# A change to a kernel

A Trainium2 kernel in raw Bass. Each change is traced through the code before it is run; then its result is given, and at the end why.

## The inputs

From the reference program:

~~~python
kernel_name = 'mk_decoder_postln_d1_seqx_r2_e0f250'
~~~

The reference program's inputs, by name, type and shape:

~~~text
x: float32 [8, 512, 512]
ctx_1024: float32 [8, 512, 512]
L0_attn_decay_logit: float32 [512]
L0_attn_W: float32 [512, 512]
L0_attn_b: float32 [512]
L0_attn_conv_w: float32 [512, 1, 5]
L0_attn_conv_b: float32 [512]
L0_xattn_igate_w: float32 [8, 1536]
L0_xattn_igate_b: float32 [8]
L0_xattn_fgate_w: float32 [8, 1536]
L0_xattn_fgate_b: float32 [8]
L0_xattn_ln_scale: float32 [512]
L0_ffn_r1_w: float32 [256, 518]
L0_ffn_r1_b: float32 [256]
L0_ffn_r2_w: float32 [32, 256]
L0_ffn_w_up: float32 [32, 2048, 512]
L0_ffn_w_down: float32 [32, 512, 1024]
L0_ffn_a_up: float32 [16, 256, 512]
L0_ffn_a_down: float32 [16, 512, 128]
~~~

## The kernel

This version passes the check below. Parts that the changes do not touch are left out, as marked.

~~~python
from contextlib import ExitStack
import concourse.bass as bass
from concourse import mybir
F32 = mybir.dt.float32
BF16 = mybir.dt.bfloat16
F16 = mybir.dt.float16
I32 = mybir.dt.int32
U32 = mybir.dt.uint32
ALU = mybir.AluOpType
ACT = mybir.ActivationFunctionType
AX = mybir.AxisListType
P = 128
NB, T, D = 8, 512, 512
C = D // P
TB = T // P
NT = NB * TB
TAPS, PAD = 5, 2
NH, DH = 8, 64
NE, NG = 32, 16
RH = D // 2
RM = RH // P
# ... lines 22 to 26 left out
NSTAT = 6
GATE = 40
GROW = 72
NP = NH // 2
# ... lines 31 to 35 left out
SPARSE_SQ = 9.99999996004197e-13
# ... lines 37 to 41 left out
        self.t, self.off, self.slot = t, off, off % 2
# ... lines 43 to 60 left out
    def at(self, name, b):
        per = len(self.names)
        return self.sem, b.line(per, self.lead * per + self.index[name] + 1)
# ... lines 64 to 67 left out
    def __init__(self, arena, size, used=0):
        self.arena, self.size, self.used = arena, size, used
    def take(self, *shape, dt=F32):
        n = 1
        for s in shape:
            n *= s
        words = n if dt not in (BF16, F16) else (n + 1) // 2
        at, self.used = self.used, self.used + words + words % 2
        assert self.used <= self.size, (self.used, self.size)
        v = self.arena[:, at:at + words]
        if dt != F32:
            v = v.bitcast(dt)
        if len(shape) == 2:
            v = v.rearrange("p (a b) -> p a b", a=shape[0])
        if len(shape) == 3:
            v = v.rearrange("p (a b c) -> p a b c", a=shape[0], b=shape[1])
        return v
# ... lines 85 to 96 left out
def decoder_kernel(nc, xT_d, kT_d, v_d, decay_d, WT_d, b_d, cw_d, cb_d, wi_d, wf_d, ib_d, fb_d, ln_d,
                   r1x_d, r1s_d, r1b_d, r2_d, wup_d, wdn_d, aup_d, adn_d, out_d):
    x2_d = nc.dram_tensor("x2_rows", (NTOK + CAP, D), F32, kind="Internal").ap()
    acc_d = nc.dram_tensor("acc_rows", (NTOK + CAP, D), F32, kind="Internal").ap()
    x2_q, acc_q = (t.rearrange("n (g d) -> (n g) d", g=C) for t in (x2_d, acc_d))
    ctx = ExitStack()
    with ctx:
# ... lines 104 to 106 left out
        def steps(name, names, lead=3):
            p = Steps(sem(name), names, lead)
            every[name.split("_")[-1]].append(p)
            return p
# ... lines 111 to 117 left out
        arena = ctx.enter_context(nc.sbuf_tensor("arena", [P, ROOM], F32))
        keep_t = ctx.enter_context(nc.sbuf_tensor("keep", [P, 1684], F32))
        one = [ctx.enter_context(nc.psum_tensor(f"bank{i}", [P, 512], F32)) for i in range(4)]
        two = [ctx.enter_context(nc.psum_tensor(f"banks{i}", [P, 1024], F32)) for i in range(2)]
        bank = one + [t[:, k * 512:(k + 1) * 512] for t in two for k in range(2)]
        keep = Room(keep_t, 1684)
        ident = keep.take(P)
# ... lines 125 to 137 left out
        room = Room(arena, ROOM)
# ... lines 139 to 150 left out
        r1x = room.take(C, RH)
        r1s = room.take(RH)
        r1b = room.take(RM)
        r2 = room.take(RM, NE)
# ... lines 155 to 160 left out
        ST = [room.take(C, T) for _ in range(2)]
        cv = [room.take(C, T) for _ in range(2)]
# ... lines 163 to 167 left out
        Dm = [room.take(2 * T) for _ in range(2)]
        vw = room.take(TB - 1, NH, VW)
        St = room.take(TB - 1, NP, VW)
        x2 = [room.take(TB, D) for _ in range(2)]
# ... lines 172 to 175 left out
        stT = gpart
# ... lines 177 to 201 left out
        mv3 = room.take(TB, 2)
        rs3 = room.take(TB)
        nb3 = room.take(TB)
# ... lines 205 to 208 left out
        st6 = room.take(TB, NSTAT)
        sqr = [hg[:, 0, :], hg[:, 1, :], zeros[:, 0:D], zeros[:, D:]]
        zeros = zeros[:, 0:D]
        lg = room.take(TB, NE)
        nmx = room.take(TB)
        pr = room.take(TB, NE)
# ... lines 215 to 219 left out
        wsum = room.take(TB)
        more_w = ST[0].rearrange("p (k c) t -> p k (c t)", k=2)
        def weights(b, j):
            return more_w[:, j - 2, :] if b.off == NB - 1 and j >= 2 else Dm[j % 2]
        def scaled(b, j):
            return cv[0][:, j, 0:INT] if b.off == NB - 1 and j >= 2 else qs[j % 2]
        tab = room.take(2)[0:1, 0:1]
        Wb = bank[0:2]
        Tb = bank[2]
        Bb = bank[3]
        Sp, Pp = two
        def decay_bank(b, h):
# ... lines 232 to 237 stand in the diff
        ld_first = sem("ld_first_consts")
        ld_w = sem("ld_retention_weights")
        ld_c = sem("ld_consts")
# ... lines 241 to 248 left out
        cs_p = steps("const_pool", ["ident0", "ident"] + [f"sel{q}" for q in range(4)] +
                     [f"selF{q}" for q in range(4)] + ["up0", "up", "identh", "gsum0"] +
                     [f"gs{c}{k}" for c in range(C) for k in range(2)] + ["iota"], 0)
        re_a = steps("ret_scalar", [x for c in range(C) for x in (f"u{c}", f"cv{c}")])
        re_v = steps("ret_vector", [x for c in range(C) for x in
                                    [f"scan{c}"] + [f"tap{k}_{c}" for k in range(TAPS - 1)]])
        re_t = steps("ret_tensor", [f"w{tb}" for tb in range(TB)])
# ... lines 256 to 261 left out
        ga_a = steps("gate_scalar", ["parts", "ig", "abs", "relu", "exp", "log", "hi", "m0", "mid", "gcol", "en", "w", "F", "Fhi", "Fm", "Fmid"])
# ... lines 263 to 265 left out
        fb_t = steps("decay_tensor", [f"f{j}" for j in range(NP)])
        at_t = steps("att_tensor", [f"s{j}" for j in range(NP)])
        pv_t = steps("pv_tensor", [f"pv{j}" for j in range(NP)])
        at_a = steps("att_scalar", [f"exp{h}" for h in range(NH)])
        at_v = steps("att_vector", [f"mul{j}" for j in range(NP)])
        qs_v = steps("qscale_vector", [f"qs{j}" for j in range(NP)])
# ... lines 272 to 274 left out
        ev_v = steps("ev_vector", [x for j in range(NP) for x in (f"neg{j}", f"den{j}", f"eps{j}", f"rec{j}", f"out{j}")])
        l2_v = steps("ln2_vector", ["bn2", "aggr2", "scaled", "sum", "bn3", "aggr3"])
        l2_p = steps("ln2_pool", ["eps2", "rstd2", "eps3", "minus3", "rstd3", "shift3"])
        n3_a = steps("ln3_scalar", [f"out{tb}" for tb in range(TB)] + ["sq"])
        ro_t = steps("router_tensor", [f"x{tb}" for tb in range(TB)] + ["st", "h0", "h1", "lg"])
        ro_a = steps("router_scalar", [f"x{tb}" for tb in range(TB)] + ["st", "h0", "h1", "lg", "exp"])
        ro_v = steps("router_vector", ["extr0", "extr1", "cnt", "msq", "var", "stats"])
# ... lines 282 to 287 stand in the diff
        room2 = Room(arena, ROOM)
        wu = [room2.take(C, 2 * INTER) for _ in range(2)]
        wd = [room2.take(J, D) for _ in range(2)]
# ... lines 291 to 308 left out
        off = room2.take(1)
        slot = room2.take(2, NT)
# ... lines 311 to 393 left out
        def _(sp):
# ... lines 395 to 408 left out
            def store_x2(b):
                sp.wait_ge(*n3_a.at(f"out{TB - 1}", b))
                for rows, done in ((x2_d, st_x2), (acc_d, st_acc)):
                    dst = rows[0:NTOK].rearrange("(n a p) d -> n p a d", a=TB, p=P)[b.line(1)]
                    sp.dma_start(dst, x2[b.slot]).then_inc(done[b.slot], 16)
            def step(n, a, s, r, x1, x2):
# ... lines 415 to 420 left out
                if x2:
                    load_x(n + 2)
            for dst, src in ((a_dec, decay_d), (cw, cw_d), (cb, cb_d), (rb, b_d)):
                sp.dma_start(dst, src).then_inc(ld_first, 16)
            load_x(b0)
            sp.dma_start(WT, WT_d).then_inc(ld_w, 16)
            sp.wait_ge(*cs_v.at("misc", b0))
            for dst, src in ((wgq[:, :, 0:NH], wi_d[:, 0:C]), (wgk[:, :, 0:NH], wi_d[:, C:2 * C]),
# ... lines 429 to 431 left out
                             (r1x, r1x_d), (r1s[0:NSTAT], r1s_d), (r1b, r1b_d), (r2, r2_d)):
                sp.dma_start(dst, src).then_inc(ld_c, 16)
            load_keys(b0)
            for rows in (x2_d, acc_d):
                sp.dma_start(rows[NTOK:NTOK + P], zeros).then_inc(st_dum, 16)
                sp.dma_start(rows[NTOK + P:], zeros[0:CAP2]).then_inc(st_dum, 16)
            load_x(b0 + 1)
# ... lines 439 to 445 stand in the diff
                s = e.slot
                sp.wait_ge(*up_t.at(f"up{J - 1}", e - 2))
                sp.dma_start(wu[s], wup_d[e.line(1)]).then_inc(ld_wu[s], 16)
                sp.wait_ge(*up_t.at(f"up{J}", e - 2))
                sp.dma_start(au[s], aup_d[pair]).then_inc(ld_au[s], 16)
                sp.wait_ge(*yr_t.at("y1", e - 2))
                sp.dma_start(wd[s], wdn_d[e.line(1)]).then_inc(ld_wd[s], 16)
                sp.dma_start(ad[s], adn_d[pair]).then_inc(ld_ad[s], 16)
            for p in range(2):
                load_expert(Batch(0, p), 0)
            with sp.Fori(0, NE // 2 - 1) as i:
# ... lines 457 to 459 left out
            sp.wait_ge(st_y, 32 * (NE - 2))
            for b in range(NB):
                src = acc_d[0:NTOK].rearrange("(n a p) d -> n p a d", a=TB, p=P)[b]
                sp.dma_start(fin[b], src).then_inc(ld_f[b], 16)
            for b in range(NB):
                sp.wait_ge(*fi_a.at("out", Batch(0, b)))
                sp.dma_start(out_d[b].rearrange("(a p) d -> p a d", p=P), fin[b]).then_inc(st_f, 16)
            sp.wait_ge(st_f, 16 * NB)
            sp.wait_ge(st_r, 64)
        @block.tensor
        def _(pe):
            start(pe, "tensor")
            pe.wait_ge(ld_w, 16)
            pe.wait_ge(*cs_p.at("ident", b0))
# ... lines 474 to 500 left out
            def first_retention(b):
                for c in range(C):
                    pe.wait_ge(*re_v.at(f"tap{TAPS - 2}_{c}", b))
                    for tb, w in enumerate(first_rows):
                        rows = slice(tb * P, (tb + 1) * P)
# ... lines 506 to 509 left out
            def retention(b, tb):
# ... lines 511 to 518 left out
                rows = slice(tb * P, (tb + 1) * P)
# ... lines 520 to 580 left out
            def scores(b, j):
# ... lines 582 to 585 left out
                for tb in range(TB):
                    rows = slice(tb * P, (tb + 1) * P)
# ... lines 588 to 620 left out
            def router_in(b, before, tiles):
                for tb in tiles:
# ... lines 623 to 628 left out
                    else:
                        pe.wait_ge(*ro_a.at("lg", b - 1))
                        pe.wait_ge(*st_a.at("S0", bl))
                        pe.wait_ge(*st_v.at("S1", bl))
                    for c in range(C):
                        m = pe.transpose(w[:, c * P:(c + 1) * P], x2[b.slot][:, tb, c * P:(c + 1) * P], ident)
                    m.then_inc(ro_t(f"x{tb}"), 1)
            def router_stats(b, before):
                pe.wait_ge(*ro_v.at("stats", b))
                pe.wait_ge(*ro_p.at("l2", b))
                if before:
                    pe.wait_ge(*ga_a.at("relu", b + 2))
                else:
                    pe.wait_ge(*st_v.at("S2", bl))
                    pe.wait_ge(*ro_a.at("st", b - 1))
                for tb in range(TB):
                    m = pe.transpose(Tb[0:NSTAT, tb * P:(tb + 1) * P], st6[:, tb, :], ident)
                m.then_inc(ro_t("st"), 1)
            def router_hidden(b, k):
                pe.wait_ge(*ro_a.at(f"x{TB - 1}", b))
                for c in range(C):
                    pe.matmul(Wb[k][:, :], r1x[:, c, k * P:(k + 1) * P], x2T[:, c, :], start=(c == 0), stop=False)
            def router_hidden_stats(b):
                pe.wait_ge(*ro_a.at("st", b))
                for k in range(RM):
                    pe.matmul(Wb[k][:, :], r1s[:, k * P:(k + 1) * P], stT, start=False, stop=True)\
                        .then_inc(ro_t(f"h{k}"), 1)
            def router_logits(b):
                pe.wait_ge(*ro_a.at("h1", b))
                for tb in range(TB):
                    for k in range(RM):
# ... lines 660 to 665 stand in the diff
                broadcast_decay(b, 0)
                broadcast_max(b, 4)
                broadcast_max(b, 5)
                scores(b, 1)
                broadcast_max(b, 6)
                broadcast_max(b, 7)
                broadcast_decay(b, 1)
                scores(b, 2)
                broadcast_decay(b, 2)
                scores(b, 3)
                broadcast_decay(b, 3)
                values(b, 0)
                values(b, 1)
                values(b, 2)
                values(b, 3)
                router_in(p, False, (0, 1))
# ... lines 682 to 693 stand in the diff
                if s:
                    broadcast_max(n - 1, 2)
                if a and s:
                    retention(n, 0)
# ... lines 698 to 736 left out
                    gates_sum(n)
                if r:
                    router_hidden(n - 2, 0)
# ... lines 740 to 750 stand in the diff
                if n.off == 1:
                    values(n - 1, 3)
                if a:
# ... lines 754 to 764 left out
            pe.wait_ge(*so_v.at("save", bl))
            for half in range(2):
                for k in range(4):
                    m = pe.transpose(Wb[half][:, k * P:(k + 1) * P], sc_all[:, half * 4 + k, :], ident)
# ... lines 769 to 848 left out
        def _(act):
            start(act, "scalar")
            act.wait_ge(ld_first, 64)
            act.activation(a_dec, a_dec, ACT.Exp, scale=-1.0).then_inc(cs_a("dec"), 1)
            act.wait_ge(*cs_v.at("tap", b0))
            def inputs(b, c):
                act.wait_ge(ld_x[c], b.line(16, 16))
                if c == 0:
                    act.wait_ge(*re_t.at(f"w{TB - 1}", b - 2))
                act.activation(ST[b.slot][:, c, :], xc[:, c, :], ACT.Identity, scale=a_one[:, c:c + 1])\
                    .then_inc(re_a(f"u{c}"), 1)
                act.activation(cv[b.slot][:, c, :], xc[:, c, :], ACT.Identity, scale=cw[:, c, PAD:PAD + 1],
                               bias=cb[:, c:c + 1]).then_inc(re_a(f"cv{c}"), 1)
            def raw_rows(b, tb):
                if tb == 0:
                    act.wait_ge(*ro_t.at("h1", b - 3))
                act.wait_ge(*re_t.at(f"w{tb}", b))
                src = Wb[tb % 2][:, :] if b.off else first_rows[tb]
                act.activation(raw[:, tb, :], src, ACT.Copy).then_inc(n1_a(f"raw{tb}"), 1)
            def norm1_out(b):
                act.wait_ge(*n1_p.at("shift", b))
                act.wait_ge(*l2_v.at("sum", b - 2))
                for tb in range(TB):
                    act.activation(x1[b.slot][:, tb, :], raw[:, tb, :], ACT.Identity, scale=rs1[:, tb:tb + 1],
                                   bias=nb1[:, tb:tb + 1]).then_inc(n1_a(f"out{tb}"), 1)
            def norm3_out(b):
                act.wait_ge(*l2_p.at("shift3", b))
                act.wait_ge(*ro_v.at("stats", b - 1))
                for tb in range(TB):
                    act.activation(x2[b.slot][:, tb, :], x2[b.slot][:, tb, :], ACT.Identity, scale=rs3[:, tb:tb + 1],
                                   bias=nb3[:, tb:tb + 1], accum_out=rsum[:, tb:tb + 1]).then_inc(n3_a(f"out{tb}"), 1)
# ... lines 880 to 890 stand in the diff
                act.wait_ge(*qs_v.at(f"qs{NP - 1}", b - 2))
                for tb in tiles:
                    act.wait_ge(*qt_t.at(f"t{tb}", b))
                    act.activation(qT[b.slot][:, :, tb * P:(tb + 1) * P],
                                   Wb[tb % 2][:, :].rearrange("p (c t) -> p c t", c=C), ACT.Copy)\
                        .then_inc(qt_a(f"q{tb}"), 1)
            def gates_0(b):
                act.wait_ge(*ga_t.at("parts", b))
                act.activation(gpart, Tb[:, :], ACT.Copy).then_inc(ga_a("parts"), 1)
            def gates_1(b):
                act.wait_ge(*ga_v.at("lo", b - 1))
                act.wait_ge(*ga_t.at("gates", b))
                act.activation(g_ig, Tb[0:NH, :], ACT.Identity, bias=gbias[0:NH]).then_inc(ga_a("ig"), 1)
                act.activation(g_ab, Tb[32:GATE, :], ACT.Abs, bias=gbias[32:GATE]).then_inc(ga_a("abs"), 1)
                act.activation(g_rl, Tb[32:GATE, :], ACT.Relu, scale=-1.0, bias=nbias[32:GATE])\
                    .then_inc(ga_a("relu"), 1)
                act.wait_ge(*ga_a.at("abs", b))
                act.activation(g_ab, g_ab, ACT.Exp, scale=-1.0).then_inc(ga_a("exp"), 1)
                act.wait_ge(*ga_a.at("exp", b))
                act.activation(g_ab, g_ab, ACT.Ln, bias=1.0).then_inc(ga_a("log"), 1)
            def gates_3(b):
# ... lines 912 to 914 left out
                act.activation(bfs[b.slot][0:NH], g_m[0:NH], ACT.Copy, scale=-1.0).then_inc(ga_a("hi"), 1)
            def gates_4(b):
                act.wait_ge(*ga_v.at("r1", b))
                act.activation(g_m0[0:NH], g_r[0:NH], ACT.Copy).then_inc(ga_a("m0"), 1)
# ... lines 919 to 938 left out
            def decays(b, h):
# ... lines 940 to 950 left out
                for tb in range(TB):
                    m = act.activation(d[:, tb * P:(tb + 1) * P], w[:, tb * P:(tb + 1) * P], ACT.Exp,
                                       bias=gcol[b.slot][:, tb, h:h + 1])
                m.then_inc(at_a(f"exp{h}"), 1)
            def first_state(b):
                act.wait_ge(*st_t.at("p0", b))
                act.activation(St[:, 0].rearrange("p j w -> p (j w)"), Wb[0][:, 0:SW], ACT.Copy).then_inc(st_a("S0"), 1)
            def router_1(b, before, tiles=range(TB)):
                if tiles[0] == 0:
                    act.wait_ge(*ro_t.at("h1", b - 1))
                    if before:
                        act.wait_ge(*n1_a.at(f"out{TB - 1}", b + 2))
                for tb in tiles:
                    act.wait_ge(*ro_t.at(f"x{tb}", b))
                    act.activation(x2T[:, :, tb * P:(tb + 1) * P],
                                   Wb[tb % 2][:, :].rearrange("p (c t) -> p c t", c=C), ACT.Copy)\
                        .then_inc(ro_a(f"x{tb}"), 1)
            def router_stats(b):
                act.wait_ge(*ro_t.at("st", b))
                act.activation(stT[0:NSTAT], Tb[0:NSTAT, :], ACT.Copy).then_inc(ro_a("st"), 1)
            def router_2(b, k):
                act.wait_ge(*ro_t.at("lg", b - 1))
                act.wait_ge(*ro_t.at(f"h{k}", b))
                act.activation(hg[:, k, :], Wb[k][:, :], ACT.Gelu, bias=r1b[:, k:k + 1]).then_inc(ro_a(f"h{k}"), 1)
            def router_3(b):
                act.wait_ge(*ro_t.at("lg", b))
                act.wait_ge(*so_v.at("lsub", b - 1))
                act.activation(lg, Wb[0][:, 0:TB * NE].rearrange("p (a e) -> p a e", a=TB), ACT.Copy)\
# ... lines 979 to 984 stand in the diff
                router_4(p - 1)
                for h in range(4, NH):
                    decays(b, h)
# ... lines 988 to 1006 stand in the diff
                if x1:
                    inputs(n + 1, 0)
                if a:
# ... lines 1010 to 1033 left out
                if r and s:
                    squares(n - 2)
# ... lines 1036 to 1044 left out
                if r and not s:
                    squares(n - 2)
                if s:
                    decays(n - 1, 7)
# ... lines 1049 to 1056 stand in the diff
                        table(ACT.Gelu)
                if a:
                    gates_3(n)
                    gates_4(n)
                if r:
                    router_2(n - 2, 0)
                    router_2(n - 2, 1)
                if a:
                    gates_5(n)
# ... lines 1066 to 1073 stand in the diff
                    decays(n, 1)
                    first_state(n)
                if r and n.off != NB - 1:
                    router_4(n - 2)
# ... lines 1078 to 1081 left out
            def rows_in(e):
                act.wait_ge(*up_t.at(f"up{J}", e - 1))
                act.wait_ge(*xr_t.at("x0", e))
                act.activation(xeT[:, :, 0:P], Xb[0][:, :].rearrange("p (c t) -> p c t", c=C), ACT.Copy)\
                    .then_inc(xr_a("x0"), 1)
                act.wait_ge(*xr_t.at("x1", e))
                act.activation(xeT[:, :, P:CAP], Xb[1][:, 0:P].rearrange("p (c t) -> p c t", c=C), ACT.Copy)\
# ... lines 1089 to 1106 left out
            def normalised(first, count):
                for i in range(first, first + count):
# ... lines 1109 to 1111 left out
                    m = act.activation(fin[n][:, tb, :], fin[n][:, tb, :], ACT.Identity, scale=ln_rs[n][:, tb:tb + 1],
                                       bias=ln_nb[n][:, tb:tb + 1])
# ... lines 1114 to 1118 left out
        def _(dve):
# ... lines 1120 to 1141 left out
            def state_scan(b, c):
                st = ST[b.slot][:, c, :]
# ... lines 1144 to 1199 left out
            def head_out(b, j):
                pv = value_banks(b, j)[:, :].rearrange("p (r t) -> p r t", r=2)[:, :, 0:TB * PVN].rearrange("p r (a w) -> p r a w", a=TB)
                dve.wait_ge(*pv_t.at(f"pv{j}", b))
                if j == 0:
                    dve.wait_ge(*ga_a.at("en", b))
                    dve.wait_ge(*ro_t.at(f"x{TB - 1}", b - 2))
                    dve.wait_ge(*n3_a.at("sq", b - 2))
                    dve.wait_ge(*ro_v.at("extr1", b - 2))
                    dve.wait_ge(st_x2[b.slot], b.landed())
                    dve.wait_ge(st_acc[b.slot], b.landed())
                if j:
                    dve.wait_ge(*ev_v.at(f"out{j - 1}", b))
                else:
                    dve.wait_ge(*ev_v.at(f"out{NP - 1}", b - 1))
                floor = en[b.slot].rearrange("p a h -> p h a")[:, 2 * j:2 * j + 2, :]
                dve.scalar_tensor_tensor(den, pv[:, :, :, DH], -1.0, floor, ALU.mult, ALU.max).then_inc(ev_v(f"neg{j}"), 1)
                dve.wait_ge(*ev_v.at(f"neg{j}", b))
                dve.tensor_tensor(den, pv[:, :, :, DH], den, ALU.max).then_inc(ev_v(f"den{j}"), 1)
                dve.wait_ge(*ev_v.at(f"den{j}", b))
                dve.tensor_scalar(den, den, CELL_EPS, None, ALU.add).then_inc(ev_v(f"eps{j}"), 1)
                dve.wait_ge(*ev_v.at(f"eps{j}", b))
                dve.reciprocal(den, den).then_inc(ev_v(f"rec{j}"), 1)
                dve.wait_ge(*ev_v.at(f"rec{j}", b))
                dst = x2[b.slot].rearrange("p a (h d) -> p h a d", d=DH)[:, 2 * j:2 * j + 2]
                dve.tensor_tensor(dst, pv[:, :, :, 0:DH], den.unsqueeze(3).to_broadcast([P, 2, TB, DH]), ALU.mult)\
                    .then_inc(ev_v(f"out{j}"), 1)
            def norm2_stats(b):
                dve.wait_ge(*l2_p.at("shift3", b - 1))
                dve.wait_ge(*ev_v.at(f"out{NP - 1}", b))
                for tb in range(TB):
                    m = dve.bn_stats(bn2[:, tb, :], x2[b.slot][:, tb, :])
                m.then_inc(l2_v("bn2"), 1)
                dve.wait_ge(*l2_v.at("bn2", b))
# ... lines 1233 to 1238 stand in the diff
                m.then_inc(l2_v("scaled"), 1)
            def norm3_sum(b):
                dve.wait_ge(*l2_v.at("scaled", b))
                dve.wait_ge(*l2_p.at("rstd2", b))
                dve.wait_ge(*n1_a.at(f"out{TB - 1}", b))
                for tb in range(TB):
                    m = dve.scalar_tensor_tensor(x2[b.slot][:, tb, :], x2[b.slot][:, tb, :], rs2[:, tb:tb + 1], x1[b.slot][:, tb, :],
                                                 ALU.mult, ALU.add)
                m.then_inc(l2_v("sum"), 1)
            def norm3_stats(b):
                dve.wait_ge(*l2_v.at("sum", b))
                for tb in range(TB):
                    m = dve.bn_stats(bn3[:, tb, :], x2[b.slot][:, tb, :])
                m.then_inc(l2_v("bn3"), 1)
                dve.wait_ge(*l2_v.at("bn3", b))
                for tb in range(TB):
                    m = dve.bn_aggr(mv3[:, tb, :], bn3[:, tb, :])
                m.then_inc(l2_v("aggr3"), 1)
            def gates_2(b):
# ... lines 1258 to 1260 left out
                dve.tensor_tensor_scan(g_cs, g_rl, g_ab, 0.0, ALU.add, ALU.add).then_inc(ga_v("cum"), 1)
                dve.wait_ge(*ga_v.at("cum", b))
                dve.wait_ge(*ga_t.at("cols", b - 1))
                dve.tensor_tensor(gm[0:NH], g_ig, g_cs, ALU.add).then_inc(ga_v("g"), 1)
# ... lines 1265 to 1268 left out
            def gates_3(b):
                dve.wait_ge(*ga_a.at("hi", b))
                dve.tensor_tensor(g_r[0:NH], g_m[0:NH], bfs[b.slot][0:NH], ALU.add).then_inc(ga_v("r1"), 1)
# ... lines 1272 to 1280 left out
                dve.wait_ge(*ga_a.at("Fm", b))
                dve.tensor_tensor(Fr[b.slot][64:64 + NH], g_r[0:NH, 0:INT], Fm[0:NH], ALU.subtract).then_inc(ga_v("Flo"), 1)
            def router_sparse(b):
# ... lines 1284 to 1290 stand in the diff
                if k == 0:
                    dve.wait_ge(*n3_a.at(f"out{TB - 1}", b))
                    dve.wait_ge(*ro_t.at("st", b - 1))
                dve.tensor_reduce(st6[:, :, 2 + k], x2[b.slot], AX.X, (ALU.min, ALU.max)[k]).then_inc(ro_v(f"extr{k}"), 1)
            def router_stats(b):
                dve.wait_ge(*n3_a.at("sq", b))
                dve.wait_ge(*ro_p.at("l2", b - 1))
                dve.wait_ge(*ro_t.at("st", b - 1))
                dve.scalar_tensor_tensor(rt, rsum, 1.0 / (D * (D - 1.0)), rsum, ALU.mult, ALU.mult).then_inc(ro_v("msq"), 1)
                dve.wait_ge(*ro_v.at("msq", b))
                dve.scalar_tensor_tensor(rvar, rsq, 1.0 / (D - 1.0), rt, ALU.mult, ALU.subtract).then_inc(ro_v("var"), 1)
                dve.tensor_scalar(st6[:, :, 0], rsum, 1.0 / D, None, ALU.mult)
# ... lines 1303 to 1316 stand in the diff
                dve.wait_ge(*so_v.at("lrec", b))
                dve.tensor_tensor(pr, pr, wsum.unsqueeze(2).to_broadcast([P, TB, NE]), ALU.mult)\
                    .then_inc(so_v("prob"), 1)
                dve.wait_ge(*so_v.at("prob", b))
            def top_two(b):
                for tb in range(TB):
                    m = dve.max(top8[:, tb, :], pr[:, tb, :])
                m.then_inc(so_v("top"), 1)
                dve.wait_ge(*so_v.at("top", b))
                for tb in range(TB):
                    m = dve.max_index(at8[:, tb, :], top8[:, tb, :], pr[:, tb, :])
                m.then_inc(so_v("at"), 1)
                dve.tensor_tensor(wsum, top8[:, :, 0], top8[:, :, 1], ALU.add).then_inc(so_v("sum2"), 1)
                dve.wait_ge(*so_v.at("sum2", b))
                dve.tensor_copy(ex2, at8[:, :, 0:2])
                dve.reciprocal(wsum, wsum).then_inc(so_v("rec2"), 1)
                dve.wait_ge(*so_v.at("rec2", b))
                io = iota_e.unsqueeze(1).to_broadcast([P, TB, NE])
                dve.tensor_tensor(oh0, io, ex2[:, :, 0:1].to_broadcast([P, TB, NE]), ALU.is_equal)
                dve.tensor_tensor(oh1, io, ex2[:, :, 1:2].to_broadcast([P, TB, NE]), ALU.is_equal)
                dve.tensor_copy(tiles_of(e_all, b), ex2)
                dve.tensor_tensor(tiles_of(w_all, b), top8[:, :, 0:2], wsum.unsqueeze(2).to_broadcast([P, TB, 2]),
                                  ALU.mult).then_inc(so_v("oh"), 1)
                dve.wait_ge(*so_v.at("oh", b))
                dve.tensor_tensor(oh0, oh0, oh1, ALU.add).then_inc(so_v("ohs"), 1)
                dve.wait_ge(*so_v.at("ohs", b))
                pair = (b - b.slot).line(NE // 2)
                dve.tensor_tensor(sc_all[:, b.slot * TB:(b.slot + 1) * TB, bass.ds(pair, NE)], oh0, pr, ALU.mult)\
                    .then_inc(so_v("save"), 1)
            def tiles_of(ap, b):
# ... lines 1347 to 1359 stand in the diff
                norm3_stats(p)
# ... lines 1361 to 1394 stand in the diff
                    retained(n + 1, 0)
                    for tb in range(TB):
                        norm1_stats(n, tb)
# ... lines 1398 to 1411 left out
                if r:
                    norm3_stats(n - 2)
# ... lines 1414 to 1501 left out
            def choices(i):
# ... lines 1503 to 1529 left out
                elif i == 28:
                    last_rows = iota_s.rearrange("p (e k) -> p e k", k=2)[:, :, 1]
# ... lines 1532 to 1549 left out
            dve.tensor_scalar(off, thf, 0.0, 2.0, ALU.is_equal, ALU.mult).then_inc(se_v("off"), 1)
# ... lines 1551 to 1618 left out
            dve.scalar_tensor_tensor(tid_l, tid_l, -1.0, emp, ALU.add, ALU.add).then_inc(lf_v("rows"), 1)
# ... lines 1620 to 1642 left out
            def redone_rows():
                rows = tid_l[:, 2 * (NE - 2):]
# ... lines 1645 to 1648 left out
                dve.tensor_tensor(fx_i, fx_f, rows, ALU.add).then_inc(fq_v("rows"), 1)
# ... lines 1650 to 1692 left out
        def _(pool):
# ... lines 1694 to 1714 left out
            pool.tensor_copy(identh, ident).then_inc(cs_p("identh"), 1)
# ... lines 1716 to 1725 left out
            def power(var, rs, eps, done_eps, wait_eps, done):
                pool.tensor_scalar(rs, var, eps, None, ALU.add).then_inc(done_eps, 1)
                pool.wait_ge(*wait_eps)
                pool.tensor_tensor(rs, rs, negh, ALU.pow).then_inc(done, 1)
            def affine(mv, rs, nb, done, b, tail):
                pool.tensor_scalar(rs, mv[:, :, 1], LN_EPS, None, ALU.add).then_inc(done("eps" + tail), 1)
                pool.tensor_scalar(nb, mv[:, :, 0], -1.0, None, ALU.mult).then_inc(done("minus" + tail), 1)
                pool.wait_ge(*done.at("eps" + tail, b))
                pool.tensor_tensor(rs, rs, negh, ALU.pow).then_inc(done("rstd" + tail), 1)
                pool.wait_ge(*done.at("rstd" + tail, b))
                pool.wait_ge(*done.at("minus" + tail, b))
                pool.tensor_tensor(nb, nb, rs, ALU.mult).then_inc(done("shift" + tail), 1)
# ... lines 1738 to 1743 stand in the diff
                pool.wait_ge(*ro_p.at("clamp", b))
                pool.tensor_tensor(st6[:, :, 1], rvar, posh, ALU.pow).then_inc(ro_p("std"), 1)
                pool.tensor_tensor(st6[:, :, 4], rsq, posh, ALU.pow).then_inc(ro_p("l2"), 1)
            def gate_chunks(b):
# ... lines 1748 to 1750 left out
                pool.wait_ge(*ro_p.at("l2", b - 2))
# ... lines 1752 to 1759 left out
            def selection_tables():
                pool.wait_ge(*ga_a.at("Fmid", bl))
                pool.wait_ge(*ga_v.at("Flo", bl))
                pool.memset(blk, 0.0)
                pool.memset(low, 0.0).then_inc(se_p("blk0"), 1)
                for i, d in enumerate((0, -1, 1, -2, 2, -3, 3)):
# ... lines 1766 to 1774 left out
                pool.iota(row_at, pattern=[[P, NT]], base=0, channel_multiplier=0, allow_small_or_imprecise_dtypes=True)
                pool.iota(iota_s.rearrange("p (e k) -> p e k", k=2), pattern=[[0, NE], [P, 2]], base=NTOK + 1,
                          channel_multiplier=1, allow_small_or_imprecise_dtypes=True).then_inc(se_p("iotas"), 1)
# ... lines 1778 to 1801 stand in the diff
                pool.tensor_copy(ix[e.slot], idx_l.rearrange("p (e k) -> p e k", k=2)[:, e.line(1)]).then_inc(done, 1)
            def gather(e):
                pool.wait_ge(*xr_t.at("x1", e - 2))
# ... lines 1805 to 1807 left out
                for k, (cols, rows) in enumerate(((slice(0, D), x2_d), (slice(D, D + P), x2_q))):
                    pool.indirect_dma_start(out=xg[e.slot][:, cols], out_offset=None, in_=rows,
# ... lines 1810 to 1816 left out
            def scatter_rows(e, k):
                cols, rows = ((slice(0, D), acc_d), (slice(D, D + P), acc_q))[k]
                pool.indirect_dma_start(out=rows,
# ... lines 1820 to 1942 left out
~~~

## The check

Each version is built for the chip and then run in the instruction-level simulator with its race detector on. The run must end, and the outputs must be finite and agree with the reference within bounds. A version can fail by a data race, a semaphore race, a deadlock, NaN or inf, wrong values, a read of memory that it has not written, or a refusal by the build. The simulator fills memory that was never written with NaN and refuses most reads of bytes that still belong to an earlier tile. The race detector takes semaphore waits and drains, with what follows from them, as order. Queue order serves between TensorE's matmuls and transposes, except in the row-tile case below; on another engine it does not order a compute instruction's write after an earlier compute instruction's read, whatever the distance. It also counts as data races, when nothing orders them, two engines on one PSUM bank and 32-partition quadrant, reads included; two matmuls from different row tiles of one tiling mode into one bank and quadrant; and two Pool instructions in which different Q7 cores both read or both write the same 16 partitions, the cores being counted from each operand's start partition. A wait on an engine's compute instruction covers its earlier compute instructions. Most reads of SBUF or PSUM bytes last written under another tensor's name are refused, padding included.

## Change 1, to the kernel above

~~~diff
--- before.py
+++ after.py
@@ -232,6 +232,10 @@
             return Wb[0] if b.off == NB - 1 and h >= 2 and h % 2 else Bb
         def query_bank(b):
             return Wb[1] if b.off == NB - 1 else Bb
+        last_x2T, last_hg = ST[1], Dm[0].rearrange("p (k t) -> p k t", k=RM)
+        last_rows_in = [Sp[:, 0:T], Sp[:, T:2 * T], Pp[:, 0:T], Pp[:, T:2 * T]]
+        def square_rows(b, tb):
+            return cv[1][:, tb, :] if b.off == NB - 1 else sqr[tb]
         def value_banks(b, j):
             return Sp if b.off == NB - 1 and j % 2 else Pp
         first_rows = [Wb[0][:, :], Wb[1][:, :], Pp[:, 0:T], Pp[:, T:2 * T]]
@@ -282,6 +286,8 @@
         so_v = steps("softmax_vector", ["lmax", "lsub", "lsum", "lrec", "prob", "top", "at",
                                        "sum2", "rec2", "oh", "ohs", "save"])
         ro_p = steps("router_pool", ["clamp", "std", "l2"])
+        rl_t = steps("lastrouter_tensor", [f"x{tb}" for tb in range(TB)] + ["st", "h0", "h1", "lg"], 0)
+        rl_a = steps("lastrouter_scalar", [f"x{tb}" for tb in range(TB)] + ["st", "h0", "h1", "lg", "exp"], 0)
         b0 = Batch(0, 0)
         bl = Batch(0, NB - 1)
         xc = xT[:, :, PAD:PAD + T]
@@ -439,7 +445,7 @@
             sp.wait_ge(*cs_v.at("misc", b0))
             run_pipeline(step)
             sp.wait_ge(*so_v.at("save", bl))
-            sp.wait_ge(*ro_t.at("lg", bl))
+            sp.wait_ge(*rl_t.at("lg", b0))
             for done in st_x2 + st_acc:
                 sp.wait_ge(done, 16 * NB // 2 + 16)
             def load_expert(e, pair):
@@ -660,6 +666,35 @@
                         m = pe.matmul(Wb[0][:, tb * NE:(tb + 1) * NE], hg[:, k, tb * P:(tb + 1) * P],
                                       r2[:, k, :], start=(k == 0), stop=(k == RM - 1))
                 m.then_inc(ro_t("lg"), 1)
+            def last_router_rows(b):
+                pe.wait_ge(*ev_v.at(f"out{NP - 1}", b))
+                for tb, w in enumerate(last_rows_in):
+                    pe.wait_ge(*n3_a.at(f"out{tb}", b))
+                    for c in range(C):
+                        m = pe.transpose(w[:, c * P:(c + 1) * P], x2[b.slot][:, tb, c * P:(c + 1) * P], ident)
+                    m.then_inc(rl_t(f"x{tb}"), 1)
+            def last_hidden(k):
+                pe.wait_ge(*rl_a.at(f"x{TB - 1}", b0))
+                for c in range(C):
+                    pe.matmul(last_rows_in[k], r1x[:, c, k * P:(k + 1) * P], last_x2T[:, c, :], start=(c == 0), stop=False)
+            def last_stats(b):
+                pe.wait_ge(*ro_v.at("stats", b))
+                pe.wait_ge(*ro_p.at("l2", b))
+                for tb in range(TB):
+                    m = pe.transpose(Bb[0:NSTAT, tb * P:(tb + 1) * P], st6[:, tb, :], ident)
+                m.then_inc(rl_t("st"), 1)
+            def last_hidden_stats():
+                pe.wait_ge(*rl_a.at("st", b0))
+                for k in range(RM):
+                    pe.matmul(last_rows_in[k], r1s[:, k * P:(k + 1) * P], stT, start=False, stop=True)\
+                        .then_inc(rl_t(f"h{k}"), 1)
+            def last_logits():
+                pe.wait_ge(*rl_a.at("h1", b0))
+                for tb in range(TB):
+                    for k in range(RM):
+                        m = pe.matmul(Pp[:, tb * NE:(tb + 1) * NE], last_hg[:, k, tb * P:(tb + 1) * P],
+                                      r2[:, k, :], start=(k == 0), stop=(k == RM - 1))
+                m.then_inc(rl_t("lg"), 1)
             def last_values(b, p):
                 broadcast_max(b, 2)
                 broadcast_max(b, 3)
@@ -682,12 +717,19 @@
                 router_in(p, False, (2, 3))
                 router_hidden(p, 0)
                 router_hidden(p, 1)
+                last_router_rows(b)
                 router_stats(p, False)
                 router_hidden_stats(p)
+                last_hidden(0)
                 router_logits(p)
+                last_hidden(1)
+                last_stats(b)
+                last_hidden_stats()
+                last_logits()
             def step(n, a, s, r, x1, x2):
-                if n.off == NB:
-                    last_values(n - 1, n - 2)
+                if n.off >= NB:
+                    if n.off == NB:
+                        last_values(n - 1, n - 2)
                     return
                 if n.off == 0:
                     first_retention(n)
@@ -740,11 +782,8 @@
                 if s:
                     broadcast_decay(n - 1, 3)
                 if r:
-                    if n.off > NB:
-                        router_hidden(n - 2, 1)
                     router_stats(n - 2, a)
-                    if n.off < NB:
-                        router_hidden(n - 2, 1)
+                    router_hidden(n - 2, 1)
                     router_hidden_stats(n - 2)
                 if s:
                     values(n - 1, 2)
@@ -880,11 +919,14 @@
             def squares(b):
                 act.wait_ge(*n3_a.at(f"out{TB - 1}", b))
                 act.wait_ge(*ro_p.at("l2", b - 1))
-                act.wait_ge(*ro_t.at("lg", b - 1))
+                if b.off == NB - 1:
+                    act.wait_ge(*re_t.at(f"w{TB - 1}", b))
+                else:
+                    act.wait_ge(*ro_t.at("lg", b - 1))
                 act.wait_ge(*ro_v.at("stats", b - 1))
                 act.wait_ge(st_dum, 64)
                 for tb in range(TB):
-                    m = act.activation(sqr[tb], x2[b.slot][:, tb, :], ACT.Square,
+                    m = act.activation(square_rows(b, tb), x2[b.slot][:, tb, :], ACT.Square,
                                        accum_out=rsq[:, tb:tb + 1])
                 m.then_inc(n3_a("sq"), 1)
             def queries(b, tiles):
@@ -979,6 +1021,26 @@
                     .then_inc(ro_a("lg"), 1)
             def table(f):
                 act.activation(tab, tab, f)
+            def last_copies(b):
+                act.wait_ge(*re_t.at(f"w{TB - 1}", b))
+                for tb, w in enumerate(last_rows_in):
+                    act.wait_ge(*rl_t.at(f"x{tb}", b0))
+                    act.activation(last_x2T[:, :, tb * P:(tb + 1) * P], w.rearrange("p (c t) -> p c t", c=C), ACT.Copy)\
+                        .then_inc(rl_a(f"x{tb}"), 1)
+            def last_stats():
+                act.wait_ge(*rl_t.at("st", b0))
+                act.wait_ge(*ro_t.at("h1", bl - 1))
+                act.activation(stT[0:NSTAT], Bb[0:NSTAT, :], ACT.Copy).then_inc(rl_a("st"), 1)
+            def last_gelu():
+                act.wait_ge(*pv_t.at("pv0", bl))
+                for k in range(RM):
+                    act.wait_ge(*rl_t.at(f"h{k}", b0))
+                    act.activation(last_hg[:, k, :], last_rows_in[k], ACT.Gelu, bias=r1b[:, k:k + 1])\
+                        .then_inc(rl_a(f"h{k}"), 1)
+            def last_logits(b):
+                act.wait_ge(*rl_t.at("lg", b0))
+                act.wait_ge(*so_v.at("lsub", b - 1))
+                act.activation(lg, Pp[:, 0:TB * NE].rearrange("p (a e) -> p a e", a=TB), ACT.Copy).then_inc(rl_a("lg"), 1)
             def last_values(b, p):
                 decays(b, 2)
                 decays(b, 3)
@@ -988,19 +1050,29 @@
                 norm3_out(p)
                 squares(p)
                 router_1(p, False)
+                norm3_out(b)
+                last_copies(b)
+                router_stats(p)
+                squares(b)
                 table(ACT.Gelu)
-                router_stats(p)
                 router_2(p, 0)
                 router_2(p, 1)
                 table(ACT.Exp)
                 router_3(p)
                 router_4(p)
+                table(ACT.Gelu)
+                last_stats()
+                last_gelu()
+                table(ACT.Exp)
+                last_logits(b)
+                router_4(b)
             def router_4(b):
                 act.wait_ge(*so_v.at("lsub", b))
-                act.activation(pr, pr, ACT.Exp).then_inc(ro_a("exp"), 1)
+                act.activation(pr, pr, ACT.Exp).then_inc((rl_a if b.off == NB - 1 else ro_a)("exp"), 1)
             def step(n, a, s, r, x1, x2):
-                if n.off == NB:
-                    last_values(n - 1, n - 2)
+                if n.off >= NB:
+                    if n.off == NB:
+                        last_values(n - 1, n - 2)
                     return
                 if s:
                     decays(n - 1, 2)
@@ -1049,8 +1121,6 @@
                 if a:
                     gates_0(n)
                     gates_1(n)
-                if n.off > NB:
-                    table(ACT.Gelu)
                 if r:
                     router_stats(n - 2)
                     if a:
@@ -1066,8 +1136,6 @@
                     gates_f(n)
                     decays(n, 0)
                     gates_g(n)
-                if n.off > NB:
-                    table(ACT.Exp)
                 if r:
                     router_3(n - 2)
                 if a:
@@ -1233,6 +1301,7 @@
                 for tb in range(TB):
                     m = dve.bn_aggr(mv2[:, tb, :], bn2[:, tb, :])
                 m.then_inc(l2_v("aggr2"), 1)
+            def norm2_scaled(b):
                 dve.wait_ge(*l2_v.at("aggr2", b))
                 for tb in range(TB):
                     m = dve.scalar_tensor_tensor(x2[b.slot][:, tb, :], x2[b.slot][:, tb, :], mv2[:, tb, 0:1], lns, ALU.subtract, ALU.mult)
@@ -1284,7 +1353,8 @@
                 dve.wait_ge(*n3_a.at("sq", b))
                 dve.wait_ge(*ro_v.at("stats", b - 1))
                 for tb in range(TB):
-                    m = dve.tensor_scalar(sqr[tb], sqr[tb], SPARSE_SQ, None, ALU.is_lt, ALU.add,
+                    rows = square_rows(b, tb)
+                    m = dve.tensor_scalar(rows, rows, SPARSE_SQ, None, ALU.is_lt, ALU.add,
                                           accum_out=nz[:, tb:tb + 1])
                 m.then_inc(ro_v("cnt"), 1)
             def router_extreme(b, k):
@@ -1303,14 +1373,14 @@
                 dve.wait_ge(*ro_v.at("cnt", b))
                 dve.tensor_scalar(st6[:, :, 5], nz, 1.0 / D, None, ALU.mult).then_inc(ro_v("stats"), 1)
             def softmax_1(b):
-                dve.wait_ge(*ro_a.at("lg", b))
+                dve.wait_ge(*(rl_a.at("lg", b0) if b.off == NB - 1 else ro_a.at("lg", b)))
                 dve.wait_ge(*so_v.at("save", b - 1))
                 dve.tensor_reduce(nmx, lg, AX.X, ALU.max).then_inc(so_v("lmax"), 1)
                 dve.wait_ge(*so_v.at("lmax", b))
                 dve.tensor_tensor(pr, lg, nmx.unsqueeze(2).to_broadcast([P, TB, NE]), ALU.subtract)\
                     .then_inc(so_v("lsub"), 1)
             def softmax_2(b):
-                dve.wait_ge(*ro_a.at("exp", b))
+                dve.wait_ge(*(rl_a.at("exp", b0) if b.off == NB - 1 else ro_a.at("exp", b)))
                 dve.tensor_reduce(wsum, pr, AX.X, ALU.add).then_inc(so_v("lsum"), 1)
                 dve.wait_ge(*so_v.at("lsum", b))
                 dve.reciprocal(wsum, wsum).then_inc(so_v("lrec"), 1)
@@ -1347,13 +1417,14 @@
                 return ap.rearrange("p (n a) e -> p n a e", a=TB)[:, b.line(1)]
             def last_values(b, p):
                 scale_queries(b, 0)
+                norm2_stats(p)
                 weigh(b, 1)
                 scale_queries(b, 1)
                 weigh(b, 2)
                 scale_queries(b, 2)
                 weigh(b, 3)
                 scale_queries(b, 3)
-                norm2_stats(p)
+                norm2_scaled(p)
                 head_out(b, 0)
                 norm3_sum(p)
                 head_out(b, 1)
@@ -1361,34 +1432,33 @@
                 head_out(b, 2)
                 head_out(b, 3)
                 norm2_stats(b)
+                norm2_scaled(b)
+                norm3_sum(b)
+                norm3_stats(b)
                 router_extreme(p, 0)
                 router_extreme(p, 1)
                 router_sparse(p)
                 router_stats(p)
-            def last_rows(b):
-                norm3_sum(b)
-                norm3_stats(b)
-                softmax_2(b - 2)
-                top_two(b - 2)
-                softmax_1(b - 1)
+                softmax_2(p - 1)
+                top_two(p - 1)
                 router_extreme(b, 0)
                 router_extreme(b, 1)
+                softmax_1(p)
                 router_sparse(b)
                 router_stats(b)
-                softmax_2(b - 1)
-                top_two(b - 1)
+                softmax_2(p)
+                top_two(p)
                 softmax_1(b)
                 softmax_2(b)
                 top_two(b)
             def step(n, a, s, r, x1, x2):
-                if n.off == NB:
-                    last_values(n - 1, n - 2)
-                    return
-                if n.off == NB + 1:
-                    last_rows(n - 2)
+                if n.off >= NB:
+                    if n.off == NB:
+                        last_values(n - 1, n - 2)
                     return
                 if r:
                     norm2_stats(n - 2)
+                    norm2_scaled(n - 2)
                     norm3_sum(n - 2)
                 first = n.off <= 1
                 if n.off == 0:
@@ -1738,6 +1808,9 @@
             def second_root(b):
                 pool.wait_ge(*l2_v.at("aggr2", b))
                 power(mv2[:, :, 1], rs2, LN_EPS, l2_p("eps2"), l2_p.at("eps2", b), l2_p("rstd2"))
+            def third_norm(b):
+                pool.wait_ge(*l2_v.at("aggr3", b))
+                affine(mv3, rs3, nb3, l2_p, b, "3")
             def roots(b):
                 pool.wait_ge(*ro_v.at("var", b))
                 pool.tensor_scalar(rvar, rvar, 0.0, None, ALU.max).then_inc(ro_p("clamp"), 1)
@@ -1778,24 +1851,29 @@
             def step(n, a, s, r, x1, x2):
                 if n.off == NB:
                     selection_tables()
-                if r and n.off <= NB:
+                    second_root(n - 2)
+                    third_norm(n - 2)
+                    second_root(n - 1)
+                    third_norm(n - 1)
+                    roots(n - 2)
+                    roots(n - 1)
+                if n.off >= NB:
+                    return
+                if r:
                     second_root(n - 2)
                 if r:
-                    pool.wait_ge(*l2_v.at("aggr3", n - 2))
-                    affine(mv3, rs3, nb3, l2_p, n - 2, "3")
+                    third_norm(n - 2)
                 if a:
                     pool.wait_ge(*n1_v.at("aggr", n))
                     pool.wait_ge(*n1_a.at(f"out{TB - 1}", n - 1))
                     affine(mv1, rs1, nb1, n1_p, n, "")
-                if n.off == NB:
-                    second_root(n - 1)
                 if r:
                     roots(n - 2)
                 if a:
                     gate_chunks(n)
             run_pipeline(step)
             pool.wait_ge(*so_v.at("save", bl))
-            pool.wait_ge(*ro_t.at("lg", bl))
+            pool.wait_ge(*rl_t.at("lg", b0))
             for done in st_x2 + st_acc:
                 pool.wait_ge(done, 16 * NB // 2 + 16)
             def columns(e, ix, done):
~~~

### Trace

1. The diff, hunk by hunk.
- Names: `last_x2T` = `ST[1]`, `last_hg` = `Dm[0]` as [P,2,512], `last_rows_in` = the four banks of `Sp` and `Pp`; `square_rows` sends batch 7's squares to `cv[1]`.
- `rl_t`, `rl_a`: new step semaphores with lead 0.
- SP: the wait on `ro_t` "lg" of `bl` becomes `rl_t` "lg".
- PE: new `last_router_rows`, `last_hidden`, `last_stats`, `last_hidden_stats`, `last_logits`, called in `last_values`; steps with `n.off > NB` do nothing.
- ACT: `squares` changes a wait for batch 7; `last_copies`, `last_stats`, `last_gelu`, `last_logits` are added; `norm3_out(b)` moves into `last_values`.
- DVE: `norm2_stats` is split into stats and `norm2_scaled`; `last_rows` is folded into `last_values`, with `norm3_sum(b)` and `norm3_stats(b)` now ahead of `router_extreme(p, 0)`.
- Pool: at `n.off == NB` both batches' roots and third norms run together; the final wait becomes `rl_t` "lg".

Here `b` is batch 7 (slot 1) and `p` is batch 6 (slot 0).

2. Counts of the new semaphores. With lead 0 and `Batch(0, 0)`, `at` gives index + 1. PE increments `x0`..`x3`, `st`, `h0`, `h1`, `lg` in list order, reaching 8. ACT increments `x0`..`x3`, `st`, `h0`, `h1`, `lg`, `exp`, reaching 9; `router_4(b)` selects `rl_a` for offset 7. `softmax_1(b)` and `softmax_2(b)` select it too. The counts agree.

3. Is `ST[1]` free when `last_copies` writes it? The line `act.wait_ge(*re_t.at(f"w{TB - 1}", b))` stands first, so PE has finished batch 7's retention rows. The other late use of this storage, `more_w`, is `ST[0]`. `cv[1]` has the same wait in `squares`, and `scaled` uses `cv[0]`. The retention body is left out; the printed lines show no later user.

4. Is `Dm[0]` free for `last_hg`? For batch 7, `weights(b, 0)` is `Dm[0]`, while pairs 2 and 3 go to `more_w`. `last_gelu` waits `pv_t.at("pv0", bl)`, which follows the values matmuls for pair 0. Shape: 1024 words as 2 by 512. Closed.

5. PSUM. `last_router_rows` waits for `out3` of batch 7, so DVE has read every `pv` bank, `Sp` included, since `value_banks` gives `Sp` to odd pairs. ACT reads bank tb after `x{tb}`, while PE writes the next, different bank. `last_hidden(0)` waits for `rl_a` `x3`, so `Sp` has been copied out. `last_logits` overwrites the first `Pp` bank, copied out as `x2`. Each hidden group keeps its own bank between its `start=True` and the stats matmul with `start=False`, so no clear of bits falls inside a group (the Trainium skill, on PSUM, makes the clear cover one whole bank in the written quadrants). `Bb` is written by `last_stats` after `n3_a` `out3` of batch 7, and ACT's decays precede that in a chain. Closed.

6. Can the new order deadlock? PE `last_router_rows(b)` needs `norm3_out(b)`; ACT there waits for `shift3` of batch 7 and `stats` of batch 6. DVE `router_stats(p)` needs `sq` of 6, which ACT issues before `norm3_out(b)`, and batch 5's `l2` and `st`. Pool's `shift3` of 7 needs `aggr3` of 7, which DVE reaches before `router_extreme(p, 0)`. PE `router_stats(p)` then needs `stats` and `l2` of 6; Pool's `roots(n - 2)` gives the latter. DVE `router_extreme(b, 0)` needs `st` of 6, and that follows. `softmax_1(p)` needs `ro_a` "lg" of 6, behind `last_hidden(0)`, which needs only `last_copies`. ACT `last_stats` needs DVE `stats` of 7, which follows `squares(b)`. No cycle appears.

7. Single-buffered statistics between batches 6 and 7, first `mv2` and `mv3`. `norm2_stats(b)` waits `l2_p.at("shift3", b - 1)`, so Pool has read both for batch 6. DVE's own read of `mv2` in `norm2_scaled(p)` precedes `out3` of 7, on which `norm2_stats(b)` waits. `rs2` for batch 7 is written after `aggr2` of 7, which follows `norm3_sum(p)` on DVE, with the waits covering it. These close.

8. Then `rs3` and `nb3`, one copy each: `rs3 = room.take(TB)`, `nb3 = room.take(TB)`. ACT `norm3_out(p)` reads `scale=rs3[:, tb:tb + 1]` and `bias=nb3[:, tb:tb + 1]` four times. Pool's new sequence is `third_norm(n - 2)`, `second_root(n - 1)`, `third_norm(n - 1)`. The second call overwrites through `pool.tensor_scalar(rs, mv[:, :, 1], LN_EPS, ...)` and `pool.tensor_scalar(nb, mv[:, :, 0], -1.0, ...)`. What makes Pool wait until ACT has finished batch 6's reads?

9. Pool's only wait there is `l2_v.at("aggr3", b)` for 7, so DVE's prefix up to `norm3_stats(b)` must carry the order. Going back along DVE:
- `norm3_stats(b)` waits on its own `sum`.
- `norm3_sum(b)` waits on `scaled`, on `l2_p` `rstd2` of 7 (Pool), and on `n1_a` `out3` of 7, an ACT instruction of the preceding step, earlier than `norm3_out(p)`.
- `norm2_stats(b)` waits on `shift3` of 6 (Pool) and `out3` (DVE).
- `head_out(b, 0)` waits on `ga_a` "en", on `ro_t` `x3` and `n3_a` "sq" of `b - 2`, which is batch 5, and on the stores of slot 1, also batch 5.
- `head_out(b, j)` waits on `pv{j}` of 7. PE issues `values(b, 3)` before `router_in(p, False, (0, 1))`, so its prefix carries no wait on batch 6's norm output in the printed lines.
- `weigh(b, 3)` is fed by `decays(b, 7)`, which stands on ACT before `norm3_out(p)`.
None requires an ACT increment at or after `norm3_out(p)`.

10. Was the order present before? DVE's old `last_values` ran `router_extreme(p, 0)`, with `dve.wait_ge(*n3_a.at(f"out{TB - 1}", b))` for batch 6, and only afterwards `last_rows` ran `norm3_sum(b)` and `norm3_stats(b)`. So `aggr3` of 7 implied the reads had ended. The change moves `norm3_stats(b)` in front of that wait, and the chain is lost. Pool and ACT are independent engines; the Trainium skill's architecture overview has them synchronise only through semaphores.

11. The remaining single buffers. `rsum` is rewritten by `norm3_out(b)` after `ro_v` `stats` of 6; `rsq` by `squares(b)` after `l2` and `stats` of 6. `st6` is rewritten after `ro_t` "st" of 6, `stT` after `ro_t` "h1" of 6, and `lg` after `lsub` of 6. These close.

12. Weighing. Counts, banks, borrowed buffers and the wait graph hold. The fault is Pool's write of `rs3` and `nb3` for batch 7 against ACT's reads for batch 6, which no semaphore orders on any schedule. The race detector should report it even where timing leaves the values intact. Forecast: a data race on these statistics.

Verdict before the run: it fails with a data race (chance of passing: 5 in 100).

### Result

The version failed with a data race.

~~~text
RaceCondition: Single-core race (core 0)
WRITE(arena) without proper synchronization with prior op READ(arena) which is Activation instruction #662, but this WRITE is only synchronized with Activation instructions through #661.
Prior Instruction I-5285 : ACT Activation wait:S[router_vector]>=54 out=[dt.float32@arena_set+37950:[[51520, 128], [1, 512]], dt.float32@arena_set+50718:[[51520, 128], [1, 1]]] in=[dt.float32@arena_set+37950:[[51520, 128], [1, 512]], dt.float32@arena_set+50714:[[51520, 128], [1, 1]], dt.float32@arena_set+50710:[[51520, 128], [1, 1]], 0] func=ActivationFunctionType.Identity  update:S[ln3_scalar]++1
Current Instruction I-8811 :  PL TensorScalarPtr wait:S[ln2_vector]>=66 out=[dt.float32@arena_set+50710:[[51520, 128], [1, 4]]] in=[dt.float32@arena_set+50703:[[51520, 128], [2, 4]], 0.00001] op0=AluOpType.add reverse0=False op1=AluOpType.bypass reverse1=False apply_transpose=False is_tensor_scalar_addr=False is_scalar_tensor_tensor=False is_tensor_tensor_scan=False negate_second_output=False  update:S[ln2_pool]++1
~~~

## Trying a fix

Steps 8 to 10 found it. Pool's write at 50710 is `rs3`, after `ln2_vector` >= 66, batch 7's "aggr3". ACT #662, waiting `router_vector` >= 54, batch 5's "stats", is tile 0 of `norm3_out(p)`. Pool must wait for batch 6's "out3", directly before `third_norm(n - 1)`.

~~~diff
--- before.py
+++ after.py
@@ -1855,4 +1855,5 @@
                     third_norm(n - 2)
                     second_root(n - 1)
+                    pool.wait_ge(*n3_a.at(f"out{TB - 1}", n - 2))
                     third_norm(n - 1)
                     roots(n - 2)
~~~

Batch 6's "out3" is count 49 of `ln3_scalar` and covers all four reads of `rs3` and `nb3`. ACT reaches it with Pool's `shift3` of batch 6 and DVE's "stats" of batch 5, both ahead of the new wait, so no cycle forms. `mv3`, `rs2`, `rsum`, `rsq` and `st6` keep their own waits. What remains is a second fault hidden by the first, most likely in a borrowed buffer whose other users are left out. Chance of passing: 88 in 100.

The patched version failed with a data race.

~~~text
RaceCondition: Single-core race (core 0)
READ(arena) without proper synchronization with prior op WRITE(arena) which is Activation instruction #687, but this READ is only synchronized with Activation instructions through #682.
Prior Instruction I-5333 : ACT Activation out=[dt.float32@arena_set+51350:[[51520, 1], [1, 1]]] in=[dt.float32@arena_set+51350:[[51520, 1], [1, 1]], 0, 1, 0] func=ActivationFunctionType.Gelu 
Current Instruction I-5340 : ACT Activation out=[dt.float32@arena_set+51350:[[51520, 1], [1, 1]]] in=[dt.float32@arena_set+51350:[[51520, 1], [1, 1]], 0, 1, 0] func=ActivationFunctionType.Exp 
~~~

### A second try, on top of the first

The first fault is gone; another that it hid now shows, between two calls of `table`. Counting ACT from `norm3_out(p)` tile 0, #662, gives `router_stats(p)` #682, `squares(b)` #683 to #686 and `table(ACT.Gelu)` #687, which writes `tab` at 51350. The next `table(ACT.Exp)` reads `tab`. ACT's waits between them, for `ro_t` "h0" and "h1", lead through PE's wait for `ro_a` "st" only to #682. Formerly the Gelu call stood before `router_stats(p)`, so that chain covered it; the change moved it behind. A repair has to put the Gelu write under a covered increment, which restoring its place does without a new semaphore. The later pairs are covered: Exp to Gelu through `ro_a` "lg" and "lsub", Gelu to Exp through `rl_a` "st" and `rl_t` "h0".

~~~diff
--- before.py
+++ after.py
@@ -1053,7 +1053,7 @@
                 norm3_out(b)
                 last_copies(b)
+                table(ACT.Gelu)
                 router_stats(p)
                 squares(b)
-                table(ACT.Gelu)
                 router_2(p, 0)
                 router_2(p, 1)
~~~

With the Gelu call ahead of `router_stats(p)`, the increment of `ro_a` "st" follows its write, PE waits for that increment before the "h0" and "h1" matmuls, and ACT waits for those before the Exp call. No count and no wait changes, so no deadlock can arise from the move. The borrowed buffers and the final handover to the expert part remain the risk, since some users of that storage are left out. Chance of passing: 86 in 100.

The patched version passed the check.

The run confirms the two patches together: the wait in Pool and the moved Gelu call; the patched version was not run on a chip. Both cure their faults by real order. Given up is the change's placing of the first Gelu call behind `router_stats(p)` and `squares(b)`. The second try's "has to" is too strict: a wait between the two calls that covers the Gelu write, or a separate, initialised word for each of them, should also do. The first try's "most likely in a borrowed buffer" proved false: the hidden fault lay in `tab`.

## Why change 1 failed

The deciding rule, from the check, is that only semaphore waits or drains, with what follows from them, order ACT's read before Pool's write. Besides the wait in `router_extreme(p, 0)`, the passing kernel had a second protection: Pool's `roots` for batch 6, waiting on "var" and so on "sq", stood before the batch 7 affine. The change moved it behind.

The second fault rests on the same rule within one engine. Queue order between two ACT instructions does not serve, so a read of `tab` needs a wait that covers the earlier write of it. In the printed lines only `table` uses `tab`, so by these lines the second fault could spoil no output.

For `rs3` and `nb3` a chip is exposed too: the Trainium skill's architecture overview says engines synchronise only through semaphores, so batch 6 may be normalised with batch 7's values (not run).

The trace in hindsight. Steps 8 to 10 decided the first fault, and the first message bears them out. Step 10 leaves out the second protection, Pool's earlier `roots` for batch 6.

Step 11 is incomplete: its "remaining single buffers" leave out `tab`, which every `table` call reads and writes, so step 12 names one fault too few. Step 1 does not list that the change moves `router_stats(p)` ahead of the first `table(ACT.Gelu)` in `last_values`, and the trace never asks which wait covers that call. The second run reported the pair, once the first fault no longer stopped the check.

Steps 3 and 9 lean on left-out bodies (retention, `weigh`, `values`). The first message supports step 9, since Pool's synchronisation ends one ACT instruction short. The patched version keeps the borrowed buffers and banks that steps 3 to 5 closed, and the wait graph of step 6 with one wait added, so in the simulator those doubts are settled.

To carry over. When a change moves a statistic for the next batch ahead of work on the previous one, check for each single-copy buffer which wait told the writing engine that the other engine's reads had ended, and whether that wait, or another that covers the reads, still precedes the write. Do the same for a scratch word that one engine reads and writes repeatedly, whenever a call on it moves past the increment that covered it.
